# A change to a kernel

A Trainium2 kernel in raw Bass. Each change is traced through the code before it is run; then its result is given, and at the end why.

## The inputs

From the reference program:

~~~python
kernel_name = 'mk_vit_tower_postln_d4_tok_img256_r4_822c09'
~~~

The reference program's inputs, by name, type and shape:

~~~text
x: float32 [16, 3, 96, 96]
L0_tok_W: float32 [64, 768]
L0_tok_b: float32 [64]
L0_attn_ln_w: float32 [64]
L0_attn_ln_b: float32 [64]
L0_attn_Wu: float32 [64, 128]
L0_attn_bu: float32 [128]
L0_attn_Wv: float32 [64, 128]
L0_attn_bv: float32 [128]
L0_attn_Wbase: float32 [64, 128]
L0_attn_bbase: float32 [128]
L0_attn_q_w: float32 [1, 128]
L0_attn_q_b: float32 [1, 128]
L0_attn_k_w: float32 [1, 128]
L0_attn_k_b: float32 [1, 128]
L0_attn_w_rel: float32 [2047]
L0_attn_Wo: float32 [128, 64]
L0_attn_bo: float32 [64]
L0_ffn_gate_w: float32 [64, 8]
L0_ffn_gate_b: float32 [8]
L0_ffn_w1: float32 [8, 64, 256]
L0_ffn_b1: float32 [8, 256]
L0_ffn_w2: float32 [8, 256, 64]
L0_ffn_b2: float32 [8, 64]
L1_attn_nu_log: float32 [64]
L1_attn_theta_log: float32 [64]
L1_attn_gamma_log: float32 [64]
L1_attn_B_re: float32 [64, 64]
L1_attn_B_im: float32 [64, 64]
L1_attn_C_re: float32 [64, 64]
L1_attn_C_im: float32 [64, 64]
L1_ffn_router_w: float32 [8, 64]
L1_ffn_w1: float32 [8, 64, 64]
L1_ffn_b1: float32 [8, 64]
L1_ffn_w2: float32 [8, 64, 64]
L1_ffn_b2: float32 [8, 64]
L2_attn_Wq: float32 [64, 64]
L2_attn_Wk: float32 [64, 64]
L2_attn_Wv: float32 [64, 64]
L2_attn_Wo: float32 [64, 64]
L2_ffn_gamma: float32 [64]
L2_ffn_beta: float32 [64]
L2_ffn_Wr: float32 [64, 8]
L2_ffn_br: float32 [8]
L2_ffn_W1: float32 [8, 64, 128]
L2_ffn_b1: float32 [8, 128]
L2_ffn_W2: float32 [8, 128, 64]
L2_ffn_b2: float32 [8, 64]
L3_attn_W: float32 [64, 64]
L3_ffn_W1: float32 [64, 256]
L3_ffn_b1: float32 [256]
L3_ffn_Wg: float32 [256, 8]
L3_ffn_bg: float32 [8]
L3_ffn_Wd: float32 [8, 256, 64]
L3_ffn_bd: float32 [8, 64]
~~~

## The kernel

This version passes the check below. Parts that the changes do not touch are left out, as marked.

~~~python
from contextlib import ExitStack
import numpy as np
import concourse.bass as bass
from concourse import mybir
ALU = mybir.AluOpType
ACT = mybir.ActivationFunctionType
AX = mybir.AxisListType.X
F32 = mybir.dt.float32
BF16 = mybir.dt.bfloat16
I32 = mybir.dt.int32
P = 128
IMAGES, SIDE, PATCH, CHANNELS = 16, 96, 16, 3
POS = (SIDE // PATCH) ** 2
TOK = IMAGES * POS
D = 64
HALF = TOK // 2
TT, NT = 96, HALF // 96
PER = IMAGES // 2
IN_K = CHANNELS * PATCH * PATCH // P
E = 8
CAP = -(-5 * TOK // (4 * E))
# ... lines 22 to 24 left out
QT = 5
# ... lines 26 to 32 left out
PI = float(np.pi)
WIDTHS = [
    ("tok_w", IN_K * D), ("tok_b_row", P), ("bv_row", P), ("ln_w", 1), ("ln_b", 1),
    ("nu", 1), ("theta", 1), ("gamma_log", 1),
# ... lines 37 to 43 stand in the diff
    ("router_w", 2 * E), ("b1_1", E // 2), ("w1_1", E // 2 * P),
    ("wq2", P), ("wk", P), ("wv2", D),
    ("gam2", 1), ("bet2", 1), ("Wr", 2 * E), ("br", E), ("b1_2", E), ("w1_2", E * P),
    ("W3", P), ("b1_3", 2), ("w1_3", 2 * P), ("Wg", 2 * E), ("bg", E), ("Wd", 2 * E * D),
# ... lines 48 to 54 left out
GROUPS = {"tok": ("tok_w", "gamma_log"), "a0": ("bu", "bo_row"), "f0": ("gate_w", "w1_0"), "f0b": ("w2_0", "w2_0"),
          "cen": ("lru_c1", "b2_2"), "r1": ("lru_b1", "w1_1"), "r2": ("wq2", "w1_2"), "r3": ("W3", "Wd")}
CONST_WIDTHS = [("ident", P), ("ident2", P), ("centre", P), ("mean", 2), ("rope_c", POS), ("rope_s", POS), ("sign", 1),
# ... lines 58 to 64 left out
BCONST_WIDTHS = [("ones_tri", 2 * TT), ("ident", P), ("id2", D), ("selk", (QT + 1) * P), ("slot_base", 2 * NT * E)]
# ... lines 66 to 72 left out
SLOT_STEP = 1024
SAT = 3.3895313892515355e38
LIMIT_A = 2.0 ** -64
LIMIT_B = 0.5 * (1 + 2.0 ** -20) * 2.0 ** 64 / SAT
# ... lines 77 to 84 stand in the diff
proj_base proj_base_sw proj_v proj_u silu_base silu_v silu_u rope_tab rope_in q_ready k_ready qk_done kern_ready ctx_done uc_ready
logits exp_in exp_out onehot counted comb_split comb_turned comb_t ctf_ready gates z_done act_out gated y_done
guarded
lru_u lru_w
# ... lines 89 to 93 left out
def tower(nc, patches, weights, consts, bconsts, sels, maskk, iota, rows0, bias3, scratch, out):
    with ExitStack() as ctx:
        def sb(name, shape, dt=F32):
            return ctx.enter_context(nc.sbuf_tensor(name, shape, dt))
        S = {n: ctx.enter_context(nc.semaphore(n)) for n in SEMS}
# ... lines 99 to 103 left out
        def w(name, rows=P, r0=0):
            a, b = OFF[name]
            return WT[r0:r0 + rows, a:b]
        def c(name, rows=P, r0=0):
            a, b = COFF[name]
            return CT[r0:r0 + rows, a:b]
        def cb(name, rows=P, r0=0):
            a, b = BOFF[name]
            return BT[r0:r0 + rows, a:b]
# ... lines 113 to 120 left out
        ones = sb("ones", [P, HALF])
# ... lines 122 to 125 left out
        QP, QS, KP, KS = (sb(n, [P, TOK]) for n in ("qp", "qs", "kp", "ks"))
        QF, KF = sb("q_rot", [P, TOK]), sb("k_rot", [P, TOK])
        ST, KT = sb("s_biased", [P, 8, POS]), sb("kernel_T", [P, 8, POS])
        UC = sb("u_ctx", [P, TOK])
# ... lines 130 to 132 left out
        m6 = [sb(f"gate_col{i}", [P, 2 * NT]) for i in range(6)]
# ... lines 134 to 142 left out
        HG = sb("hidden_gated", [P, GRING, 2, HALF])
        DT = HR[0:CAP, :, :, :]
        IN_X, SLOTS = 4, E * CAP
        x_flat, g_flat = X[:, :, :].rearrange("p k t -> p (k t)"), HG[:, :, :, :].rearrange("p g h n -> p (g h n)")
# ... lines 147 to 153 stand in the diff
        XD = sb("x0_slots", [P, SLOTS // 2])
        HD = [[x[:, 0:4 * CAP] for x in pair] for pair in ((U, B1), (B2, UC))]
        YP, YN = (x[0:CAP, 0:E * D].rearrange("p (s f) -> p s f", s=2) for x in (KS, QP))
        YS = QF[0:CAP, 0:E * D].rearrange("p (e d) -> p e d", d=D)
        PB = QS[:, 0:HALF]
# ... lines 159 to 210 left out
        PS = ctx.enter_context(nc.psum_tensor("ps", [P, 8, 512], F32))
        ZA, ZB, G, YB, MB = 0, 2, 4, 6, 7
        def two(bank, rows=P, r0=0):
            return PS[r0:r0 + rows, bank:bank + 2, 0:HALF]
        def flat2(bank, n, rows=P):
            return PS[0:rows, bank:bank + 2, :].rearrange("p b f -> p (b f)")[:, 0:n]
        def halves(ap):
            return ap.rearrange("p (h n) -> p h n", h=2)
        psY = PS[:, YB, 0:HALF]
        psVar = PS[0:TT, G, 0:2 * NT]
        psBC = PS[:, G + 1, 0:HALF]
# ... lines 222 to 225 left out
        def cols(t):
            return slice(t * TT, (t + 1) * TT)
# ... lines 228 to 230 left out
        def key_rows(engine, part, h):
            at = 64 + part * IMAGES + h * PER
            engine.dma_start(KB[at:at + PER, :], kp3[:, part, h * NT * D:(h + 1) * NT * D]).then_inc(S["k_bcast"], 16)
# ... lines 234 to 237 left out
        def rows(h):
            return slice(h * 64, h * 64 + 64)
        def img(b):
            return (b % 2) * 64, b // 2
        FFN = {1: E // 2, 2: E}
# ... lines 243 to 257 stand in the diff
            return engine.tensor_scalar(DT[:, e, :, :].rearrange("p h n -> p (h n)"), token_ids(),
                                        c("slot_id", CAP)[:, e:e + 1], None, ALU.is_equal)
        block = ctx.enter_context(nc.Block())
        @block.sync
        def _(sp):
            def load(group, sem):
                a, b = OFF[GROUPS[group][0]][0], OFF[GROUPS[group][1]][1]
                sp.dma_start(WT[:, a:b], weights[:, a:b]).then_inc(S[sem], 16)
            load("tok", "tok_w")
            for k in range(IN_K):
                sp.dma_start(X[:, k, :], patches[k]).then_inc(S[f"patch{k}"], 16)
            sp.dma_start(CT[:, :], consts).then_inc(S["const"], 16)
            load("a0", "w_a0")
            load("cen", "w_cen")
# ... lines 272 to 279 stand in the diff
            load("r1", "w_r1")
            sp.dma_start(KB[112:120, :], maskk).then_inc(S["maskk"], 16)
            sp.wait_ge(S["zero3"], 3)
            sp.dma_start(BR[0:65:32, :], bias3).then_inc(S["bias3"], 16)
            for g in ("r2", "r3"):
                load(g, "w_" + g)
            for part in range(3):
                sp.wait_ge(S["k_parts"], part + 1)
                key_rows(sp, part, 0)
            for q in range(FT):
                if q < FT - 1:
                    sp.wait_ge(S["out_act"], q + 1)
                else:
                    sp.wait_ge(S["out_dve"], 1)
                if q == 0:
                    for h in range(2):
                        sp.dma_start(out[h * HALF + 2 * P:(h + 1) * HALF, :], O[32 * h:32 * h + 32, 0, :])\
                            .then_inc(S["stored"], 16)
                else:
                    at = ((q - 1) // 2) * HALF + ((q - 1) % 2) * P
                    sp.dma_start(out[at:at + P, :], O[:, q, :]).then_inc(S["stored"], 16)
            sp.wait_ge(S["stored"], 6 * 16)
        @block.gpsimd
        def _(pool):
# ... lines 304 to 311 left out
            fills = [(eps[:, 0:1], EPS), (eps[:, 1:2], EPS * EPS), (ones[:, :], 1.0), (SC[:, :, :, :], NEG), (PR[:, :, :, :], 0.0), (VB[:, :, :, :], 0.0),
# ... lines 313 to 321 left out
            hi = float(np.float32(6.28125))
            link(pool.tensor_scalar(par[:, 4:5], par[:, 7:8], -hi, par[:, 2:3], ALU.mult, ALU.add))
            link(pool.tensor_scalar(par[:, 4:5], par[:, 7:8], -(2 * PI - hi), par[:, 4:5], ALU.mult, ALU.add))
# ... lines 325 to 334 left out
            pool.tensor_tensor(RT[:, 2, :], RT[:, 2, :], RT[:, 3, :], ALU.add).then_inc(S["rope_tab"], 1)
# ... lines 336 to 339 left out
            link(pool.tensor_scalar(ck[:, 1:2], tt1[:, 0:1], 1.0, None, ALU.add))
            known = 1
            while known < POS - 1:
# ... lines 343 to 350 left out
                link(pool.tensor_tensor(ck[:, new], ck[:, new], tt1[:, 0:n], ALU.subtract))
                link(pool.tensor_tensor(sk[:, new], sk[:, new], tt2[:, 0:n], ALU.add))
                known += n
            pool.tensor_scalar(Cin[:, :], ck[:, :], par[:, 3:4], None, ALU.mult).then_inc(S["lru_tab"], 1)
# ... lines 355 to 367 stand in the diff
                             cb("id2", 64).unsqueeze(1).to_broadcast([64, POS, D])).then_inc(S["idrep"], 1)
            pool.wait_ge(S["idrep"], 1)
            pool.tensor_copy(QB[64:120, :], cb("selk", 56, 64)).then_inc(S["idrep"], 1)
            pool.wait_ge(S["idrep"], 2)
            pool.wait_ge(S["w_r2"], 16)
            pool.tensor_scalar(WRG[:, :], w("Wr"), w("gam2"), None, ALU.mult).then_inc(S["wr_gam"], 1)
            for a, b, keys in CUT:
                pool.wait_ge(S["topped"], b * HEADS)
                pool.tensor_tensor(SE[:, a:b, :, 0:keys].rearrange("p j h s -> p (j h) s"),
                                   SC[:, a:b, :, 0:keys].rearrange("p j h s -> p (j h) s"),
                                   top[:, a:b, :, 0].rearrange("p j h -> p (j h)").unsqueeze(2)
                                   .to_broadcast([P, (b - a) * HEADS, keys]), ALU.subtract).then_inc(S["sub2"], 1)
            pool.wait_ge(S["top_sum"], 1)
            for n, (a, b, keys) in enumerate(CUT):
                pool.wait_ge(S["exp2_out"], n + 1)
                pool.tensor_tensor(SE[:, a:b, :, 0:keys].rearrange("p j h s -> p (j h) s"),
                                   SE[:, a:b, :, 0:keys].rearrange("p j h s -> p (j h) s"),
                                   d20[1][:, a * HEADS:b * HEADS].unsqueeze(2).to_broadcast([P, (b - a) * HEADS, keys]),
# ... lines 386 to 396 left out
        def _(pe):
            mm = pe.matmul
            def idle(n, bank):
                for _ in range(n):
                    mm(PS[:, bank, :], idle_in[:, 0:P], idle_in[:, :], start=True, stop=True)
            def variance(k):
                idle(2, ZA)
                pe.wait_ge(S["sq"], k + 1)
                for t in range(NT):
                    last = mm(psVar[:, 2 * t:2 * t + 2], SQ[:, cols(t)], c("mean"),
                              start=True, stop=True)
                last.then_inc(S["var"], 1)
            def broadcast(dst, at):
                for t in range(NT):
                    for h in range(2):
                        last = mm(dst[rows(h), cols(t)], RS[:, at + 2 * t + h:at + 2 * t + h + 1].to_broadcast([TT, D]),
                                  c("ident", TT)[:, 0:TT], start=True, stop=True)
                last.then_inc(S["bc"], 1)
            def spread(k):
                bank = {1: YB, 4: MB}.get(k, ZA)
                idle(0 if k in (1, 3, 4) else 3, bank)
# ... lines 418 to 426 left out
            def ffn(n, src):
# ... lines 428 to 431 left out
                def up(ch):
                    z = ZA if ch % 2 == 0 else ZB
                    if ch >= 2:
                        pe.wait_ge(S["act_out"], BASE[n] + ch - 1)
                    for h in range(2):
                        last = mm(PS[:, z + h, 0:HALF], w1[rows(h), ch, :], src[rows(h), :], start=True, stop=True)
                    last.then_inc(S["z_done"], 1)
# ... lines 439 to 450 left out
                def bias2(start):
                    pe.wait_ge(S["ctf_ready"], n)
                    mm(psY, w(f"b2_{n}"), CTF[:, :], start=start, stop=False, skip_group_check=True)
                early = {1: 4, 2: 5}[n]
                for ch in range(early):
                    up(ch)
                pe.wait_ge(S["comb_split"], n)
                for t in range(NT):
                    last = pe.transpose(psCT[:, cols(t)], comb3[:, 2 * t:2 * t + 2, :].rearrange("p i e -> p (i e)"),
                                        cb("ident", TT)[:, 0:TT])
# ... lines 461 to 463 left out
                if n == 2:
                    up(5)
# ... lines 466 to 477 left out
                else:
                    gate(0, G)
                    up(6)
                    up(7)
                    pe.wait_ge(S["hp"], 6)
                    residual("ident")
# ... lines 484 to 497 left out
                    for ch in range(4, chunks):
                        down(ch)
            def experts0():
# ... lines 501 to 517 stand in the diff
                    return last
                def up(s):
                    pe.wait_ge(S["xd_in"], s + 1)
                    for r in range(2):
                        for ch in range(2):
                            for g in range(2):
# ... lines 524 to 539 stand in the diff
                    last.then_inc(S["ys_done"], 1)
                def bring_back(s):
                    pe.wait_ge(S["ys_in"], s + 1)
# ... lines 543 to 554 stand in the diff
                tri = cb("ones_tri", TT).rearrange("p (a t) -> p a t", a=2)
                mm(psN, tri[0:1, 0, :], cb("slot_base", 1).rearrange("p (i e) -> p i e", e=E),
                   start=True, stop=False, skip_group_check=True)
                mm(psN, tri[:, 1, :], ohb[:, :, :], start=False, stop=False, skip_group_check=True)
                for k in range(2 * NT - 1):
                    later = 2 * NT - 1 - k
                    last = mm(psN[:, k + 1:2 * NT, :], tri[:, 0, :],
# ... lines 562 to 597 stand in the diff
            pe.wait_ge(S["still"], 1)
            idle(6, ZA)
            pe.wait_ge(S["filled"], 3)
            pe.wait_ge(S["tok_w"], 16)
            for j in range(2):
                mm(PS[:, ZB + j, :].rearrange("p (a e) -> p a e", a=4), ones[:, 0:P],
                   w("bv_row").unsqueeze(1).to_broadcast([P, 4, P]), start=True, stop=False, skip_group_check=True)
            pe.wait_ge(S["rows_c"], 2)
            mm(psY, w("tok_b_row"), ones[:, :], start=True, stop=False, skip_group_check=True)
            tokw = w("tok_w").rearrange("p (k d) -> p k d", k=IN_K)
            for k in range(IN_K):
                pe.wait_ge(S[f"patch{k}"], 16)
                for h in range(2):
                    last = mm(PS[rows(h), YB, 0:HALF], tokw[:, k, :], X[:, k, h * HALF:(h + 1) * HALF],
                              start=False, stop=(k == IN_K - 1), skip_group_check=True)
# ... lines 613 to 617 left out
            idle(3, ZA)
            pe.wait_ge(S["xn"], 1)
            for bank, name, sem in ((ZA, "Wbase", "proj_base"), (G, "Wbase_sw", "proj_base_sw")):
                for h in range(2):
                    last = mm(PS[:, bank + h, 0:HALF], w(name)[rows(h), :], XN[rows(h), :], start=True, stop=True)
                last.then_inc(S[sem], 1)
            for b8 in range(PER):
                r0 = (b8 % 2) * 64
                for h in range(2):
                    last = mm(PS[r0:r0 + POS, ZB + h, (b8 // 2) * P:(b8 // 2 + 1) * P],
                              XN[rows(h), b8 * POS:(b8 + 1) * POS], w("Wv")[rows(h), :],
                              start=False, stop=True, skip_group_check=True)
            last.then_inc(S["proj_v"], 1)
            for h in range(2):
                last = mm(PS[:, YB + h, 0:HALF], w("Wu")[rows(h), :], XN[rows(h), :], start=True, stop=True)
            last.then_inc(S["proj_u"], 1)
            pe.wait_ge(S["silu_base"], 2)
            idle(4, G)
            pe.wait_ge(S["k_ready"], 1)
            idle(3, G)
            pe.wait_ge(S["rope_tab"], 5)
            for n, part in enumerate((QP, QS)):
                pe.wait_ge(S["q_ready"], n + 1)
                by_parity = part[:, :].rearrange("p (q a n) -> p a q n", a=2, n=POS)
                for a in range(2):
                    mm(PS[a * 64:a * 64 + POS, ZA, 0:HALF].rearrange("p (q n) -> p q n", n=POS), RT[:, 2, :],
                       by_parity[:, a], start=(n == 0), stop=False, skip_group_check=True)
                for b in range(IMAGES):
                    r0, q = img(b)
                    last = mm(PS[r0:r0 + POS, ZA, q * POS:(q + 1) * POS], KF[:, b * POS:(b + 1) * POS],
                              part[:, b * POS:(b + 1) * POS], start=False, stop=(n == 1), skip_group_check=True)
            last.then_inc(S["qk_done"], 1)
            pe.wait_ge(S["silu_u"], 1)
            pe.wait_ge(S["hp"], 1)
            residual("ident")
            idle(1, G)
# ... lines 654 to 661 left out
            mm(psY, w("bo_row"), ones[:, :], start=False, stop=False, skip_group_check=True)
            idle(1, MB)
            pe.wait_ge(S["uc_ready"], 1)
            for h in range(2):
                last = mm(PS[rows(h), YB, 0:HALF], w("Wo"), UC[:, h * HALF:(h + 1) * HALF],
                          start=False, stop=True, skip_group_check=True)
# ... lines 668 to 670 left out
            pe.wait_ge(S["w_f0"], 16)
            logits(0, XC, w("gate_w"))
            for t in range(NT):
                last = pe.transpose(PS[0:TT, ZA, t * P:(t + 1) * P], XC[:, cols(t)], c("ident"))
            last.then_inc(S["x0_t"], 1)
            spread(1)
            experts0()
            residual("ident")
            idle(2, ZA)
            pe.wait_ge(S["guarded"], 1)
            mm(psY, c("centre"), RY[:, :], start=False, stop=True, skip_group_check=True).then_inc(S["acc"], 1)
            variance(2)
            spread(2)
            pe.wait_ge(S["w_r1"], 16)
            pe.wait_ge(S["hp"], 3)
            for bank, name in ((ZA, "lru_b1"), (ZB, "lru_b2")):
                for h in range(2):
                    last = mm(PS[:, bank + h, 0:HALF], w(name)[rows(h), :], HP[rows(h), :], start=True, stop=True)
                last.then_inc(S["lru_u"], 1)
            pe.wait_ge(S["cen_c"], 1)
            residual("ident")
            idle(9, MB)
            for which, (name, src) in enumerate((("lru_c1", WC), ("lru_c2", WS))):
                pe.wait_ge(S["lru_w"], which + 1)
                for h in range(2):
                    last = mm(PS[rows(h), YB, 0:HALF], w(name), src[:, h * HALF:(h + 1) * HALF],
                              start=False, stop=(which == 1), skip_group_check=True)
# ... lines 698 to 702 left out
            pe.wait_ge(S["hp"], 4)
# ... lines 704 to 707 left out
            for t in range(NT):
                last = mm(PS[0:TT, ZA, t * P:(t + 1) * P], XC[:, cols(t)], w("wk"), start=True, stop=True)
            last.then_inc(S["k_done"], 1)
            spread(4)
            pe.wait_ge(S["hp"], 5)
            for h in range(2):
                last = mm(PS[:, ZB + h, 0:HALF], w("wq2")[rows(h), :],
                          HP[rows(h), :].rearrange("p (b n) -> p n b", n=POS), start=True, stop=True)
                last = mm(PS[:, ZB + h, HALF:320], w("wq2")[rows(h), :],
                          HP[rows(h), :].rearrange("p (b n) -> p n b", n=POS)[:, 8 * LAST:POS], start=True, stop=True)
            last.then_inc(S["q_done"], 1)
            for b8 in range(PER):
                for hp in range(2):
                    for h in range(2):
                        last = mm(PS[hp * 64:hp * 64 + POS, G + h, b8 * 32:(b8 + 1) * 32],
                                  HP[rows(h), b8 * POS:(b8 + 1) * POS],
                                  w("wv2")[rows(h), hp * 32:(hp + 1) * 32], start=True, stop=True)
            last.then_inc(S["v2_done"], 1)
            residual("ident")
            mm(PS[0:TT, MB, 0:E], w("bet2", 64).to_broadcast([64, TT]), w("Wr", 64)[:, 0:E], start=True, stop=True)\
                .then_inc(S["wr_bet_mm"], 1)
            idle(6, ZA + 1)
# ... lines 730 to 793 left out
            mm(psY, w("wo2"), CX[:, :], start=False, stop=True, skip_group_check=True).then_inc(S["acc"], 1)
# ... lines 795 to 808 left out
            pe.wait_ge(S["hp"], 7)
# ... lines 810 to 841 left out
            pe.wait_ge(S["hp"], 8)
# ... lines 843 to 860 left out
            def bias(q, a=0, b=D):
                mm(y3(q, a, b), one3[:, 0:n3(q)], BD3[:, a * E:b * E], start=True, stop=False, skip_group_check=True)
            def part(q, ch, a=0, b=D):
                return mm(y3(q, a, b), tok3(q, ch), wd[:, ch, a * E:b * E], start=False, stop=(ch == 1),
                          skip_group_check=True)
# ... lines 866 to 893 left out
        def _(act):
# ... lines 895 to 899 left out
            def square(k, sem, count):
                act.wait_ge(S[sem], count)
                if k == 4:
                    act.activation(in_strips(SQ[:, :]), strips(psY), ACT.Square).then_inc(S["sq"], 1)
                else:
                    act.activation(SQ[:, :], psY, ACT.Square).then_inc(S["sq"], 1)
# ... lines 906 to 909 left out
                act.activation(SD[0:TT, 0:2 * NT], psVar, ACT.Sqrt, bias=eps[0:TT, 0:1]).then_inc(S["sd"], 1)
# ... lines 911 to 914 left out
            def hidden(n, func, chunk):
                for ch in chunk:
                    at = BASE[n] + ch
                    act.wait_ge(S["z_done"], at + 1)
                    if at >= RING:
                        act.wait_ge(S["gated"], at - RING + 1)
                    act.activation(HR[:, at % RING, :, :], two(ZA if ch % 2 == 0 else ZB), func,
                                   bias=w(f"b1_{n}")[:, ch:ch + 1]).then_inc(S["act_out"], 1)
# ... lines 923 to 936 left out
            act.activation(halves(B1[:, :]), two(ZA), ACT.Silu, bias=w("bbase")).then_inc(S["silu_base"], 1)
            act.wait_ge(S["proj_base_sw"], 1)
            act.activation(halves(B2[:, :]), two(G), ACT.Silu, bias=w("bbase_sw")).then_inc(S["silu_base"], 1)
            act.wait_ge(S["silu_base"], 2)
            for dst, src, nm_ in ((QP, B1, "q_%s"), (QS, B2, "q_%s_sw")):
                act.activation(dst[:, :], src[:, :], ACT.Identity, bias=w(nm_ % "b"), scale=w(nm_ % "w"))\
# ... lines 943 to 947 left out
            act.activation(halves(U[:, :]), two(YB), ACT.Silu, bias=w("bu")).then_inc(S["silu_u"], 1)
            table(ACT.Sqrt)
            square(1, "acc", 2)
            act.wait_ge(S["x0_t"], 1)
            act.wait_ge(S["rs"], 2)
            for t in range(NT):
                for h in range(2):
                    act.activation(XK[:, h * NT + t, :], PS[0:TT, ZA, t * P + h * D:t * P + (h + 1) * D], ACT.Copy,
                                   scale=RS[:, 2 * t + h:2 * t + h + 1]).then_inc(S["x0_ready"], 1)
# ... lines 957 to 959 left out
            act.wait_ge(S["slot_b"], 1)
            act.activation(SLB[:, :, :], two(ZB), ACT.Copy).then_inc(S["slot_in"], 1)
            table(ACT.Sqrt)
            act.wait_ge(S["xd_done"], 1)
            for s in range(2):
                act.activation(XD[:, 2 * s * CAP:2 * (s + 1) * CAP], psD[:, 2 * s * CAP:2 * (s + 1) * CAP], ACT.Copy)\
# ... lines 966 to 973 stand in the diff
            square(3, "acc", 4)
            table(ACT.Gelu)
            act.wait_ge(S["w_r1"], 16)
            act.wait_ge(S["exp_in"], 2)
            act.activation(m6[2][0:TT, :], m6[1][0:TT, :], ACT.Tanh, scale=0.5).then_inc(S["exp_out"], 1)
            hidden(1, ACT.Gelu, range(E // 2))
# ... lines 980 to 986 left out
            act.activation(q2b[:, :], qres[0:64, :], ACT.Copy).then_inc(S["q_mid"], 1)
            act.activation(QA[64:128, :], qres[64:128, :], ACT.Copy).then_inc(S["q_low"], 1)
            act.wait_ge(S["v2_done"], 1)
            for hp in range(2):
                for h in range(2):
                    act.activation(VB[hp * 64:hp * 64 + POS, :, h * PER:(h + 1) * PER, hp * DH:(hp + 1) * DH],
                                   PS[hp * 64:hp * 64 + POS, G + h, 0:256].rearrange("p (b a d) -> p a b d", a=2, d=DH),
                                   ACT.Copy).then_inc(S["v2_ready"], 1)
            act.wait_ge(S["late_keys"], 1)
            act.activation(SC[0:96, LAST, :, HALF_KEYS:POS],
                           PS[0:96, MB, 0:HEADS * HALF_KEYS].rearrange("p (h s) -> p h s", h=HEADS), ACT.Copy)\
# ... lines 998 to 1005 left out
            act.activation(PT[:, 1, :], flat2(ZB, QT * P), ACT.Copy).then_inc(S["prob2_copied"], 1)
            act.wait_ge(S["ctx2_done"], 1)
            act.activation(CX[:, :].rearrange("p (b n) -> p b n", n=POS),
                           PS[:, MB, 0:PER * SPAD].rearrange("p (b n) -> p b n", n=SPAD)[:, :, 0:POS],
                           ACT.Copy).then_inc(S["ctx2_ready"], 1)
# ... lines 1011 to 1015 left out
            act.activation(m6[2][0:TT, :], m6[1][0:TT, :], ACT.Tanh, scale=0.5).then_inc(S["exp_out"], 1)
# ... lines 1017 to 1021 left out
            act.activation(XT[:, :], PS[:, ZB, 0:HALF], ACT.Copy).then_inc(S["x3_ready"], 1)
            act.wait_ge(S["h3_t"], 1)
            act.activation(HB[:, :, :].rearrange("p b d -> p (b d)"), flat2(G, PER * P, POS), ACT.Copy)\
# ... lines 1025 to 1036 left out
            for ch in range(2):
                act.wait_ge(S["z_done"], CHUNKS + ch + 1)
                for dst, a, b in ((HH[:, ch, 0:4 * P], 0, 2 * P), (HH[:, ch, 4 * P:TOK], 2 * P, HALF)):
                    act.activation(halves(dst), two(ZA if ch == 0 else ZB)[:, :, a:b], ACT.Gelu,
                                   bias=w("b1_3")[:, ch:ch + 1]).then_inc(S["h3_ready"], 1)
            act.wait_ge(S["logits3_T"], 1)
            act.activation(LT[:, :], PS[:, MB, 0:P + 64], ACT.Copy).then_inc(S["logits3_in"], 1)
# ... lines 1044 to 1047 left out
            act.activation(YM[0:64, 0, :, E], PS[0:64, YB, 0:D], ACT.Copy).then_inc(S["hres_in"], 1)
# ... lines 1049 to 1056 left out
            def root3(a, b):
                act.wait_ge(S["ss"], b)
                act.activation(SD[:, a:b], ss[:, a:b], ACT.Sqrt, bias=eps[:, 0:1], scale=1.0 / D).then_inc(S["sd"], 1)
            def out3(q):
                p = 64 if q == 0 else P
                act.activation(O[0:p, q, :], R[0:p, q, :], ACT.Copy, scale=m6[5][0:p, q:q + 1]).then_inc(S["out_act"], 1)
# ... lines 1063 to 1075 left out
        def _(dve):
# ... lines 1077 to 1085 left out
            def centre_rows(a, parts, groups, sem):
# ... lines 1087 to 1089 left out
                dve.scalar_tensor_tensor(x, sums, -1.0 / D, x, ALU.mult, ALU.add).then_inc(S[sem], 1)
            def variance(k):
                dve.wait_ge(S["sq"], k + 1)
                if k == 4:
                    dve.tensor_copy(in_strips(XC[:, :]), strips(psY)).then_inc(S["xc"], 1)
                else:
                    dve.tensor_copy(XC[:, :], psY).then_inc(S["xc"], 1)
# ... lines 1097 to 1099 left out
            def normalise(k, dst, sem, spread=psBC):
                dve.wait_ge(S["bc"], k + 1 if k < 5 else k + 2)
                dve.tensor_tensor(dst, XC[:, :], spread, ALU.mult).then_inc(S[sem], 1)
# ... lines 1103 to 1118 left out
            def top2(n):
# ... lines 1120 to 1124 left out
                dve.tensor_tensor(m6[1][0:p, :], best[0:p, :, 1], best[0:p, :, 0], ALU.subtract).then_inc(S["exp_in"], 1)
# ... lines 1126 to 1155 left out
            def gate_hidden(n):
                for ch in range(FFN[n]):
                    at = BASE[n] + ch
                    dve.wait_ge(S["act_out"], at + 1)
                    if at >= GRING:
                        dve.wait_ge(S["y_done"], at - GRING + 1)
                    dve.wait_ge(S["gates"], at + 1)
# ... lines 1163 to 1180 left out
            dve.wait_ge(S["hp"], 1)
            dve.tensor_scalar(XN[:, :], QF[:, 0:HALF], w("ln_w"), w("ln_b"), ALU.mult, ALU.add).then_inc(S["xn"], 1)
# ... lines 1183 to 1200 left out
            dve.tensor_tensor(KF[:, :], KP[:, :], KS[:, :], ALU.add).then_inc(S["k_ready"], 1)
# ... lines 1202 to 1207 left out
            link(dve.scalar_tensor_tensor(ST[:, :, :], s8, 1.0 / MPE,
                                          w("bias_rel").unsqueeze(1).to_broadcast([P, 8, POS]), ALU.mult, ALU.add))
# ... lines 1210 to 1215 left out
            step(dve.tensor_reduce(csum[:, 0:cen_n], cen, AX, ALU.add))
# ... lines 1217 to 1221 left out
            dve.scalar_tensor_tensor(cen, csum[:, 0:cen_n].unsqueeze(2).to_broadcast([P, cen_n, D]), -1.0 / D, cen,
                                     ALU.mult, ALU.add).then_inc(S["cen_c"], 1)
            def router(n, scaled):
# ... lines 1225 to 1229 left out
                if n == 0:
                    link(dve.tensor_tensor(lg[0:p, :, :], lg[0:p, :, :],
                                           w("gb0", p).unsqueeze(1).to_broadcast([p, k, E]), ALU.add))
                if n == 2:
                    link(dve.tensor_tensor(lg[0:p, :, :], psL, RS[:, 2 * NT:4 * NT].unsqueeze(2).to_broadcast([p, k, E]),
                                           ALU.mult))
                    link(dve.tensor_tensor(lg[0:p, :, :], lg[0:p, :, :],
                                           BRC[:, :].unsqueeze(1).to_broadcast([p, k, E]), ALU.add))
# ... lines 1238 to 1241 left out
            def experts0():
                k = 2 * NT
                count = t8[1][0:TT, :, :]
                dve.wait_ge(S["counted"], 1)
                link(dve.tensor_tensor(count, psN, ohb[:, :, :], ALU.mult))
# ... lines 1247 to 1264 stand in the diff
                    step(dve.tensor_scalar(YN[:, s, :], psS[s], 0.0, -SAT, ALU.min, ALU.max))
                    sync()
                    dve.tensor_tensor(staged(YS[:, :, :].rearrange("p e d -> p (e d)"))[:, s], YP[:, s, :].rearrange("p (g f) -> p g f", g=2),
# ... lines 1268 to 1279 stand in the diff
                dve.wait_ge(S["back"], 1)
                step(dve.tensor_tensor(RY[:, :], psBack, PB[:, :], ALU.mult))
                step(dve.tensor_scalar(nf[:, :], psBack, LIMIT_A, LIMIT_B, ALU.mult, ALU.mult))
                sync()
# ... lines 1284 to 1287 left out
            link(dve.tensor_reduce(m6[0][0:TT, :], lg[0:TT, :, :], AX, ALU.max))
            top_first(None, lg, m6[0], t8[1], m6[1], TT, 2 * NT)
            dve.tensor_tensor(in_order(ohb[:, :, :]), by_tile(t8[1][0:TT, :, :]), by_tile(col(m6[1], TT, 2 * NT)), ALU.is_equal)\
               .then_inc(S["onehot"], 1)
            dve.tensor_tensor(t8[0][0:TT, :, :], lg[0:TT, :, :], col(m6[0], TT, 2 * NT), ALU.subtract)\
               .then_inc(S["exp_in"], 1)
            normalise(1, HP[:, :], "hp")
            experts0()
            variance(2)
            normalise(2, HP[:, :], "hp")
# ... lines 1298 to 1300 left out
            def over_images(tab):
                return tab[:, :].unsqueeze(1).unsqueeze(1).to_broadcast([P, 2, 8, POS])
# ... lines 1303 to 1306 left out
            link(dve.tensor_tensor(ua[:, :], ua[:, :], ub[:, :], ALU.add))
            link(dve.tensor_tensor_scan(wst[:, :], rr[:, :], ua[:, :], 0.0, ALU.mult, ALU.add))
# ... lines 1309 to 1312 left out
            normalise(3, HP[:, :], "hp")
# ... lines 1314 to 1321 left out
            link(dve.tensor_tensor(by_half(k1f[:, :]), psK, RS[:, 0:2 * NT].rearrange("p (t h) -> p h t", h=2)
                                   .unsqueeze(3).to_broadcast([TT, 2, NT, D]), ALU.mult))
            dve.tensor_copy(kp3[:, 0, :], k1f[:, :]).then_inc(S["k_parts"], 1)
            dve.wait_ge(S["bc"], 5)
            dve.tensor_tensor(strips(HP[:, :]), in_strips(XC[:, :]), in_strips(psBC), ALU.mult).then_inc(S["hp"], 1)
# ... lines 1327 to 1338 left out
            dve.tensor_tensor(BRC[:, :], PS[0:TT, MB, 0:E], w("br", TT), ALU.add).then_inc(S["wr_bet"], 1)
# ... lines 1340 to 1383 left out
            dve.tensor_scalar(XN[:, :], XN[:, :], w("gam2"), w("bet2"), ALU.mult, ALU.add).then_inc(S["xn"], 1)
# ... lines 1385 to 1413 left out
            def centre_wd(ch):
                dve.scalar_tensor_tensor(wd[:, ch], wd_sums[:, ch].unsqueeze(1).to_broadcast([P, D, E]), -1.0 / D,
                                         wd[:, ch], ALU.mult, ALU.add).then_inc(S["wd_c"], 1)
# ... lines 1417 to 1428 left out
            dve.tensor_tensor(t8[0][:, 0:FT, :], lg[:, 0:FT, :], col(m6[0], P, FT), ALU.subtract).then_inc(S["exp_in"], 1)
# ... lines 1430 to 1433 left out
            dve.tensor_tensor(comb[:, 0:FT, :], t8[2][:, 0:FT, :], col(m6[3], P, FT), ALU.mult).then_inc(S["comb3_done"], 1)
# ... lines 1435 to 1451 left out
            def rstd3(n, a, b):
                dve.wait_ge(S["sd"], 10 + n)
                dve.reciprocal(m6[5][:, a:b], SD[:, a:b]).then_inc(S["rs"], 1)
# ... lines 1455 to 1469 left out
def _constants():
    cst = np.zeros((P, CCOLS), np.float32)
    bcs = np.zeros((P, BCOLS), np.float32)
    def put(dst, off, name, a, r0=0):
        s, e = off[name]
        dst[r0:r0 + a.shape[0], s:e] = a.reshape(a.shape[0], -1)
# ... lines 1476 to 1492 left out
    slot = np.arange(QT * P)
# ... lines 1494 to 1510 left out
    sels = np.concatenate([sel1.reshape(8 * E, -1), sel2.reshape(8 * E, -1)], 1)
    bf = mybir.dt.np(BF16)
    return cst, bcs.astype(bf), sels.astype(bf), np.ascontiguousarray(mask).astype(bf)
def _pack(i):
    pk = np.zeros((P, WCOLS), np.float32)
    def put(name, a, r0=0):
        s, e = OFF[name]
        pk[r0:r0 + a.shape[0], s:e] = a.reshape(a.shape[0], -1)
    def col(name, a):
        put(name, a.reshape(-1, 1))
# ... lines 1521 to 1528 left out
    def over(name, a):
        put(name, np.tile(a.reshape(1, -1), (P, 1)))
    def swap(a):
        return np.concatenate([a[..., 64:], a[..., :64]], -1)
    put("tok_w", i["L0_tok_W"].T.reshape(IN_K, P, D).transpose(1, 0, 2))
    put("tok_b_row", np.tile(i["L0_tok_b"], 2).reshape(1, -1))
    both("ln_w", i["L0_attn_ln_w"].reshape(-1, 1))
    both("ln_b", i["L0_attn_ln_b"].reshape(-1, 1))
    both("nu", i["L1_attn_nu_log"].reshape(-1, 1))
    both("theta", i["L1_attn_theta_log"].reshape(-1, 1))
    both("gamma_log", i["L1_attn_gamma_log"].reshape(-1, 1))
    put("bv_row", i["L0_attn_bv"].reshape(1, -1))
# ... lines 1541 to 1550 left out
    at = np.arange(POS)
    both("bias_rel", i["L0_attn_w_rel"][MPE - 1 + at[:, None] - at[None, :]])
    put("Wo", i["L0_attn_Wo"])
    put("bo_row", np.tile(i["L0_attn_bo"], 2).reshape(1, -1))
    def parts(name, b2):
# ... lines 1556 to 1561 stand in the diff
    put("w2_0", i["L0_ffn_w2"].reshape(2 * E, P, D).transpose(1, 0, 2))
    cr, ci = i["L1_attn_C_re"].T, i["L1_attn_C_im"].T
    put("lru_c1", np.concatenate([cr, ci]))
    put("lru_c2", np.concatenate([ci, cr]))
    put("w2_1", i["L1_ffn_w2"].reshape(E // 2, P, D).transpose(1, 0, 2))
    parts("b2_1", i["L1_ffn_b2"])
    diag("wo2", i["L2_attn_Wo"].T)
    put("w2_2", i["L2_ffn_W2"].transpose(1, 0, 2))
    parts("b2_2", i["L2_ffn_b2"])
    br, bi = i["L1_attn_B_re"].T, i["L1_attn_B_im"].T
    both("lru_b1", np.concatenate([br, bi], 1))
    both("lru_b2", np.concatenate([bi, br], 1))
    diag("router_w", i["L1_ffn_router_w"].T)
    put("b1_1", i["L1_ffn_b1"].reshape(E // 2, P).T)
    both("w1_1", i["L1_ffn_w1"].transpose(1, 0, 2).reshape(D, E // 2 * P))
    both("wq2", np.concatenate([i["L2_attn_Wq"].T, i["L2_attn_Wq"].T], 1))
    diag("wk", i["L2_attn_Wk"].T)
    both("wv2", i["L2_attn_Wv"].T.reshape(D, 2, 2, DH).transpose(0, 2, 1, 3).reshape(D, D))
    both("gam2", i["L2_ffn_gamma"].reshape(-1, 1))
    both("bet2", i["L2_ffn_beta"].reshape(-1, 1))
    diag("Wr", i["L2_ffn_Wr"])
    over("br", i["L2_ffn_br"])
    put("b1_2", i["L2_ffn_b1"].T)
    both("w1_2", i["L2_ffn_W1"].transpose(1, 0, 2).reshape(D, E * P))
    diag("W3", i["L3_attn_W"])
    put("b1_3", i["L3_ffn_b1"].reshape(2, P).T)
    both("w1_3", i["L3_ffn_W1"])
    put("Wg", i["L3_ffn_Wg"].reshape(2, P, E).transpose(1, 0, 2))
# ... lines 1590 to 1598 stand in the diff
    i = {k: np.asarray(v) for k, v in inputs.items()}
    side = SIDE // PATCH
    x = i["x"].reshape(IMAGES, CHANNELS, side, PATCH, side, PATCH).transpose(1, 3, 5, 0, 2, 4)
    cst, bcs, sels, mask = _constants()
    arrays = {
        "patches": np.ascontiguousarray(x.reshape(IN_K, P, TOK)),
        "weights": _pack(i),
        "consts": cst,
        "bconsts": bcs,
        "sels": sels,
# ... lines 1609 to 1615 stand in the diff
    args = [nc.dram_tensor(n, a.shape, mybir.dt.from_np(a.dtype), kind="ExternalInput").ap()
            for n, a in arrays.items()]
    scratch = nc.dram_tensor("k_scratch", (3, TOK, D), BF16, kind="Internal").ap()
    out = nc.dram_tensor("out_0", (TOK, D), F32, kind="ExternalOutput").ap()
    tower(nc, *args, scratch, out)
    r = run(nc, [arrays], core_ids=[0])
    return r.results[0]["out_0"].reshape(IMAGES, POS, D)
~~~

## The check

Each version is built for the chip and then run in the instruction-level simulator with its race detector on. The run must end, and the outputs must be finite and agree with the reference within bounds. A version can fail by a data race, a semaphore race, a deadlock, NaN or inf, wrong values, a read of memory that it has not written, or a refusal by the build. The simulator fills memory that was never written with NaN and refuses most reads of bytes that still belong to an earlier tile.

## Change 1, to the kernel above

~~~diff
--- before.py
+++ after.py
@@ -37,7 +37,7 @@
     ("bu", 1), ("bbase", 1), ("bbase_sw", 1),
     ("q_w", 1), ("q_b", 1), ("q_w_sw", 1), ("q_b_sw", 1), ("k_w", 1), ("k_b", 1), ("k_w_sw", 1), ("k_b_sw", 1),
     ("Wu", P), ("Wbase", P), ("Wbase_sw", P), ("Wv", P), ("bias_rel", POS), ("Wo", D), ("bo_row", P),
-    ("gate_w", 2 * E), ("gb0", E), ("w1_0", E * P),
+    ("gate_w", 2 * E), ("gb0", E), ("b1_0", 2 * E), ("w1_0", E * P),
     ("w2_0", 2 * E * D),
     ("lru_c1", D), ("lru_c2", D), ("w2_1", E // 2 * D), ("b2_1", P), ("wo2", P), ("w2_2", E * D), ("b2_2", P),
     ("lru_b1", P), ("lru_b2", P),
@@ -77,8 +77,8 @@
 SEMS = """tok_w const bconst sels maskk patch0 patch1 patch2 patch3 patch4 patch5
 w_a0 w_f0 w_f0b w_cen w_r1 w_r2 w_r3
 zero3 rows_c wo_c cen_c wr_gam wr_bet_mm wr_bet rows_zero still topped replaced filled idrep
-iota0 rows0 x0_t x0_ready slot slot_b slot_in disp_dve disp_pool xd_done xd_in z0 h0_dve h0_act ys_done ys_in
-put_dve put_pool gate0 gate0_b gate0_in back
+iota0 rows0 x0_t x0_ready slot slot_b slot_in disp xd_done xd_in z0 h0_dve h0_act ys_done ys_in
+put gate0 gate0_b gate0_in back
 acc sq xc var sd rs bc hp xn
 dve_step act_step pool_step
 lru_exp lru_ang lru_sin lru_tab
@@ -147,7 +147,7 @@
         DS = [x_flat[0:TT, i * SLOTS:(i + 1) * SLOTS] for i in range(IN_X)] \
             + [g_flat[0:TT, i * SLOTS:(i + 1) * SLOTS] for i in range(2 * NT - IN_X)]
         IO = sb("slot_iota", [TT, SLOTS])
-        BR0 = sb("bias0_rows", [33, E * D])
+        BR0 = sb("bias0_row", [1, E * D])
         XK = sb("x0_tok", [TT, 2 * NT, D])
         slot = sb("slot_of_token", [TT, 2 * NT])
         SLB = KP[:, :].rearrange("p (h n) -> p h n", h=2)
@@ -243,15 +243,14 @@
         BASE = {1: 0, 2: E // 2}
         CHUNKS = E // 2 + E
         GATE_AT = {1: [G, ZA, ZB, G], 2: [G, ZA, G, ZB, ZA, G, ZB, ZA]}
-        PUT_DVE, PUT_POOL = [0, 1, 4, 3, 6], [5, 2, 7]
-        POOL_TILE = 2 * NT - 1
-        def putter(e):
-            return ("put_dve", PUT_DVE.index(e) + 1) if e in PUT_DVE else ("put_pool", PUT_POOL.index(e) + 1)
         def staged(x):
             return x.rearrange("p (g s f) -> p s g f", g=2, s=2)
         psD = PS[:, G, 0:SLOTS // 2]
         psS = [PS[0:CAP, bank, 0:4 * D] for bank in (MB, G + 1)]
         psBack = PS[:, G, 0:HALF]
+        def bias0(s, g, j):
+            at = 2 * (4 * g + 2 * s) + j
+            return w("b1_0")[:, at:at + 1]
         def token_ids():
             return SLB[0:CAP, :, :].rearrange("p h n -> p (h n)")
         def put_rows(engine, e):
@@ -272,8 +271,7 @@
             load("f0", "w_f0")
             sp.dma_start(BT[:, :], bconsts).then_inc(S["bconst"], 16)
             sp.dma_start(IO[:, :], iota).then_inc(S["iota0"], 16)
-            sp.dma_start(BR0[0:4, :], rows0[0:4, :]).then_inc(S["rows0"], 16)
-            sp.dma_start(BR0[32:33, :], rows0[4:5, :]).then_inc(S["rows0"], 16)
+            sp.dma_start(BR0[:, :], rows0).then_inc(S["rows0"], 16)
             sp.wait_ge(S["rows_zero"], 4)
             sp.dma_start(SL[0:8 * E, :], sels).then_inc(S["sels"], 16)
             load("f0b", "w_f0b")
@@ -355,13 +353,6 @@
             pool.tensor_scalar(Sin[:, :], sk[:, :], par[:, 3:4], c("sign"), ALU.mult, ALU.mult).then_inc(S["lru_tab"], 1)
             pool.tensor_scalar(Cout[:, :], ck[:, :], c("sign"), None, ALU.mult).then_inc(S["lru_tab"], 1)
             pool.tensor_scalar(Sout[:, :], sk[:, :], -1.0, None, ALU.mult).then_inc(S["lru_tab"], 1)
-            pool.wait_ge(S["iota0"], 16)
-            pool.wait_ge(S["slot"], 1)
-            pool.tensor_scalar(DS[POOL_TILE], IO[:, :], slot[:, POOL_TILE:POOL_TILE + 1], None, ALU.is_equal)\
-                .then_inc(S["disp_pool"], 1)
-            pool.wait_ge(S["slot_in"], 1)
-            for e in PUT_POOL:
-                put_rows(pool, e).then_inc(S["put_pool"], 1)
             gates32(1)
             pool.wait_ge(S["bconst"], 16)
             pool.tensor_copy(KB[0:64, :].rearrange("p (s e) -> p s e", s=POS),
@@ -501,17 +492,8 @@
                 w1 = w("w1_0").rearrange("p (e c f) -> p e c f", c=2, f=P)
                 w2 = w("w2_0").rearrange("p (e c d) -> p e c d", c=2, d=D)
                 slots = SLOTS // 2
-                def before_up(s):
-                    for g in range(2):
-                        mm(PS[:, 2 * s + g, 0:4 * CAP].rearrange("p (j n) -> p j n", j=4),
-                           BR0[0:4, (2 * s + g) * P:(2 * s + g + 1) * P],
-                           c("ident")[0:4, 0:4].unsqueeze(2).to_broadcast([4, 4, CAP]),
-                           start=True, stop=False, skip_group_check=True)
                 def dispatch(i):
-                    if i == POOL_TILE:
-                        pe.wait_ge(S["disp_pool"], 1)
-                    else:
-                        pe.wait_ge(S["disp_dve"], i + 1)
+                    pe.wait_ge(S["disp"], i + 1)
                     for g in range(2):
                         last = mm(psD[rows(g), :], XK[:, i, :], DS[i][:, g * slots:(g + 1) * slots],
                                   start=(i == 0), stop=(i == 2 * NT - 1), skip_group_check=True)
@@ -524,16 +506,16 @@
                                 j = 2 * r + ch
                                 last = mm(PS[:, 2 * s + g, j * CAP:(j + 1) * CAP], w1[rows(g), 2 * s + r, ch, :],
                                           XD[rows(g), (2 * s + r) * CAP:(2 * s + r + 1) * CAP],
-                                          start=False, stop=True, skip_group_check=True)
+                                          start=True, stop=True)
                     last.then_inc(S["z0"], 1)
                 def before_down(s):
-                    mm(psS[s].rearrange("p (g f) -> p g f", g=2), ones[32:33, 0:CAP], staged(BR0[32:33, :])[:, s],
+                    mm(psS[s].rearrange("p (g f) -> p g f", g=2), ones[0:1, 0:CAP], staged(BR0[:, :])[:, s],
                        start=True, stop=False, skip_group_check=True)
                 def down(s):
-                    for g in range(2):
-                        pe.wait_ge(S["h0_act" if g == 0 else "h0_dve"], s + 1)
-                        for r in range(2):
+                    for r in range(2):
+                        for g in range(2):
                             e = 4 * g + 2 * s + r
+                            pe.wait_ge(S["h0_act" if g == 0 else "h0_dve"], 4 * s + 2 * r + 2)
                             for ch in range(2):
                                 last = mm(psS[s][:, (2 * g + r) * D:(2 * g + r + 1) * D], HD[s][g][:, (2 * r + ch) * CAP:(2 * r + ch + 1) * CAP], w2[:, e, ch, :],
                                           start=False, stop=(ch == 1), skip_group_check=True)
@@ -543,12 +525,13 @@
                     for g in range(2):
                         for r in range(2):
                             e = 4 * g + 2 * s + r
-                            sem, count = putter(e)
-                            pe.wait_ge(S[sem], count)
+                            pe.wait_ge(S["put"], 4 * s + 2 * g + r + 1)
                             for h in range(2):
                                 last = mm(psBack[rows(h), :], YS[:, e, :], DT[:, e, h, :],
                                           start=(s == g == r == 0), stop=(s == g == r == 1), skip_group_check=True)
                     return last
+                pe.wait_ge(S["rows0"], 16)
+                before_down(1)
                 idle(4, YB)
                 pe.wait_ge(S["bconst"], 16)
                 pe.wait_ge(S["onehot"], 1)
@@ -562,36 +545,29 @@
                               ohb[:, k, :].unsqueeze(1).to_broadcast([TT, later, E]),
                               start=False, stop=(later == 1), skip_group_check=True)
                 last.then_inc(S["counted"], 1)
-                pe.wait_ge(S["rows0"], 32)
-                pe.wait_ge(S["x0_ready"], 2 * NT)
-                before_up(0)
+                idle(2, YB)
                 pe.wait_ge(S["slot"], 1)
+                before_down(0)
                 for h in range(2):
                     for t in range(NT):
                         i = h * NT + t
                         last = mm(PS[:, ZB + h, cols(t)], slot[:, i:i + 1].to_broadcast([TT, P]), c("ident", TT)[:, 0:TT],
                                   start=True, stop=True)
                 last.then_inc(S["slot_b"], 1)
-                for i in range(3):
-                    dispatch(i)
-                before_down(0)
-                dispatch(3)
-                dispatch(4)
-                pe.wait_ge(S["slot_in"], 1)
-                before_up(1)
-                dispatch(5).then_inc(S["xd_done"], 1)
-                up(0)
-                up(1)
+                pe.wait_ge(S["x0_ready"], 2 * NT)
+                for i in range(2 * NT):
+                    last = dispatch(i)
+                last.then_inc(S["xd_done"], 1)
                 pe.wait_ge(S["gate0"], 1)
                 for t in range(NT):
                     for h in range(2):
                         last = mm(psBC[rows(h), cols(t)], m6[3][0:TT, 2 * t + h:2 * t + h + 1].to_broadcast([TT, D]),
                                   c("ident", TT)[:, 0:TT], start=True, stop=True)
                 last.then_inc(S["gate0_b"], 1)
+                up(0)
+                up(1)
                 pe.wait_ge(S["w_f0b"], 16)
                 down(0)
-                pe.wait_ge(S["gate0_in"], 1)
-                before_down(1)
                 down(1)
                 bring_back(0)
                 bring_back(1).then_inc(S["back"], 1)
@@ -966,8 +942,9 @@
                    .then_inc(S["xd_in"], 1)
             for s in range(2):
                 act.wait_ge(S["z0"], s + 1)
-                act.activation(HD[s][0], PS[:, 2 * s, 0:4 * CAP], ACT.Relu)\
-                   .then_inc(S["h0_act"], 1)
+                for j in range(4):
+                    act.activation(HD[s][0][:, j * CAP:(j + 1) * CAP], PS[:, 2 * s, j * CAP:(j + 1) * CAP], ACT.Relu,
+                                   bias=bias0(s, 0, j)).then_inc(S["h0_act"], 1)
             act.wait_ge(S["gate0_b"], 1)
             act.activation(PB[:, :], psBC, ACT.Copy).then_inc(S["gate0_in"], 1)
             square(2, "acc", 3)
@@ -1247,18 +1224,21 @@
                 dve.tensor_reduce(slot[:, :], count, AX, ALU.add).then_inc(S["slot"], 1)
                 dve.wait_ge(S["slot"], 1)
                 dve.wait_ge(S["iota0"], 16)
-                for i in range(POOL_TILE):
-                    dve.tensor_scalar(DS[i], IO[:, :], slot[:, i:i + 1], None, ALU.is_equal).then_inc(S["disp_dve"], 1)
+                for i in range(2 * NT):
+                    dve.tensor_scalar(DS[i], IO[:, :], slot[:, i:i + 1], None, ALU.is_equal).then_inc(S["disp"], 1)
                 dve.wait_ge(S["exp_out"], 1)
                 link(dve.tensor_reduce(m6[2][0:TT, :], ex[0:TT, :, :], AX, ALU.add))
                 dve.reciprocal(m6[3][0:TT, :], m6[2][0:TT, :]).then_inc(S["gate0"], 1)
                 dve.wait_ge(S["slot_in"], 1)
-                def put(n):
-                    put_rows(dve, PUT_DVE[n]).then_inc(S["put_dve"], 1)
+                def put(s):
+                    for g in range(2):
+                        for r in range(2):
+                            put_rows(dve, 4 * g + 2 * s + r).then_inc(S["put"], 1)
                 def relu(s):
                     dve.wait_ge(S["z0"], s + 1)
-                    dve.tensor_scalar(HD[s][1], PS[:, 2 * s + 1, 0:4 * CAP], 0.0, None,
-                                      ALU.max).then_inc(S["h0_dve"], 1)
+                    for j in range(4):
+                        dve.tensor_scalar(HD[s][1][:, j * CAP:(j + 1) * CAP], PS[:, 2 * s + 1, j * CAP:(j + 1) * CAP],
+                                          bias0(s, 1, j), 0.0, ALU.add, ALU.max).then_inc(S["h0_dve"], 1)
                 def finite(s):
                     dve.wait_ge(S["ys_done"], s + 1)
                     step(dve.tensor_scalar(YP[:, s, :], psS[s], 0.0, SAT, ALU.max, ALU.min))
@@ -1268,12 +1248,9 @@
                                       YN[:, s, :].rearrange("p (g f) -> p g f", g=2),
                                       ALU.add).then_inc(S["ys_in"], 1)
                 put(0)
+                relu(0)
+                relu(1)
                 put(1)
-                put(2)
-                relu(0)
-                put(3)
-                relu(1)
-                put(4)
                 finite(0)
                 finite(1)
                 dve.wait_ge(S["gate0_in"], 1)
@@ -1556,6 +1533,7 @@
         diag(name, np.tile(b2, (4, 1)))
     diag("gate_w", i["L0_ffn_gate_w"])
     over("gb0", i["L0_ffn_gate_b"])
+    put("b1_0", i["L0_ffn_b1"].reshape(2 * E, P).T)
     w10 = i["L0_ffn_w1"].transpose(1, 0, 2).reshape(D, 2, E * P)
     put("w1_0", w10[:, 0])
     put("w1_0", w10[:, 1], 64)
@@ -1590,9 +1568,6 @@
     over("bg", i["L3_ffn_bg"])
     put("Wd", i["L3_ffn_Wd"].reshape(E, 2, P, D).transpose(2, 1, 3, 0))
     return pk
-def _rows0(b1, b2):
-    by_bank = b1.reshape(2, 2, 2, 2, P).transpose(2, 3, 1, 0, 4)
-    return np.concatenate([by_bank.reshape(4, 4 * P), b2.reshape(1, E * D)], 0).astype(np.float32)
 def kernel(**inputs):
     import concourse.bacc as bacc
     from concourse.bass_utils import run_bass_kernel_spmd as run
@@ -1609,7 +1584,7 @@
         "maskk": mask,
         "iota": np.tile((SLOT_STEP * np.arange(E)[:, None] + np.arange(CAP)[None, :] + 1).reshape(1, -1), (TT, 1))
         .astype(np.float32),
-        "rows0": _rows0(i["L0_ffn_b1"], i["L0_ffn_b2"]),
+        "rows0": i["L0_ffn_b2"].reshape(1, -1),
         "bias3": np.tile(i["L3_ffn_bd"].T.reshape(1, -1), (3, 1)).astype(np.float32),
     }
     nc = bacc.Bacc("TRN2", target_bir_lowering=False, num_devices=1)
~~~

### Trace

1. Hunks in order.
- WIDTHS: `("b1_0", 2 * E)` is added inside group f0.
- SEMS: `disp` and `put` replace the dve/pool pairs.
- `BR0` goes from `[33, E * D]` to `[1, E * D]`.
- The `putter` tables go; `bias0(s, g, j)` is added.
- sync: one DMA for rows0, so the semaphore ends at 16.
- gpsimd: one dispatch tile and three `put_rows` are removed, with their waits.
- PE: `before_up` is gone, `up` uses start=True, `down` has new counts, `bring_back` waits on `put`. `before_down(1)` moves to the head of experts0, `before_down(0)` moves to after `slot`, and the waits on `slot_in` and `gate0_in` are gone.
- ACT: four Relu instructions with bias per s. DVE: four add/max per s, six dispatch tiles, eight puts.
- Host: packs b1_0; rows0 is only b2.

2. Constants. TOK = 16*36 = 576, HALF = 288, NT = 3, CAP = ceil(2880/32) = 90, SLOTS = 720, D = 64, E = 8. Banks: ZA 0-1, ZB 2-3, G 4, G+1 5, YB 6, MB 7. `psS[0]` is bank 7, rows 0:90, columns 0:256. `psS[1]` is bank 5 (G+1), rows 0:90, columns 0:256. `psBC = PS[:, G + 1, 0:HALF]` is bank 5, all rows, columns 0:288. `psD` and `psBack` are in bank 4.

3. Is the bias column indexing right? `at = 2 * (4 * g + 2 * s) + j` with j = 2r+ch gives 2e+ch for e = 4g+2s+r. For s=1, g=1, j=3 it is 15, the last of 16 columns. Host: `reshape(2 * E, P).T` puts expert e, chunk ch in column 2e+ch. These match. Group f0 runs from gate_w to w1_0, so the column arrives with w_f0. PE waited for w_f0 before its up matmuls, and ACT and DVE wait on `z0` behind them, so the read is ordered.

4. rows0. The host array is (1, 512), BR0 is [1, 512], one DMA gives 16, and the PE waits for 16. `ones[0:1, 0:CAP]` and `staged(BR0[:, :])[:, s]` both lie on partition 0, K = 1. The output is [90, 2, 128]. Shapes agree.

5. Counts. ACT gives h0_act 4 per s. In `down(0)`, r=0 waits 2 (j=0,1 done) and r=1 waits 4; in `down(1)` the waits are 6 and 8. The chunks used are 2r and 2r+1, so each count covers them. h0_dve has the same shape. `put` goes s, g, r; `bring_back` waits 4s+2g+r+1: 1, 2, 3, 4, then 5 to 8. The order agrees. `disp`: DVE gives 6, `dispatch(i)` waits i+1, last 6.

6. Does start=True in `up` harm neighbours? Four column ranges j*90 share a bank. The Trainium skill's PSUM page says that a first matmul clears bits, not data, over the bank. Each range is written once with nothing to add, so the data stay. `up(1)` on banks 2-3 overwrites the slot broadcast that ACT reads into SLB. It waits `xd_in` 2, incremented by ACT after the SLB copy, and dispatch output is read by ACT later still on its FIFO. That access is ordered without the removed wait on `slot_in`.

7. Now bank 5. PE order: `before_down(1)` (bank 5, start=True), psN, `before_down(0)` (bank 7), slot broadcast (2-3), dispatch (4), then the gate broadcast `mm(psBC[rows(h), cols(t)], ..., start=True, stop=True)` over bank 5, rows 0:128, columns 0:288, then `up`, `down(0)`, `down(1)`. Does the bias row written first survive? The broadcast covers rows 0:90 and columns 0:256 entirely, with start=True, so b2 for s=1 is overwritten with gate values. `down(1)` then accumulates with start=False where bits are set, onto the gates. So s=1 experts get gate plus product, without b2. That is a finite, wrong sum.

8. Who reads bank 5 meanwhile? ACT: after all eight Relus it waits `gate0_b` 1 and runs `act.activation(PB[:, :], psBC, ACT.Copy)`, which increments `gate0_in`. The old PE code had `pe.wait_ge(S["gate0_in"], 1)` before touching bank 5 again; it is removed. In the new PE code `down(1)` waits h0_act 6 for its first matmul and 8 at most. ACT increments number 8 comes before the PB copy, not after it. h0_dve comes from DVE, which reaches its gate0_in wait only after both `finite` calls. `w_f0b` says nothing about ACT. So no path leads from the PB copy to the `down(1)` writes of psS[1].

9. Which way round could they run? The first `down(1)` matmul needs h0_act 6, while ACT still has j=2 and j=3 of s=1 and then the copy. PE writes into rows 0:90 columns 0:64 of bank 5 with the copy pending or running. PB would then hold gate plus products. The PSUM page also names this pair, a TensorE write against a ScalarE read on one bank and quadrant, as a collision. The race is unordered on every schedule.

10. The head of experts0 as well. DVE runs `normalise(1, HP[:, :], "hp")`, whose default `spread=psBC` reads bank 5, before its own experts0. PE issues `before_down(1)` with only a rows0 wait after `spread(1)`. The printed lines give no wait for `hp` 2 between them; the old first write of bank 5 followed `gate0`, which DVE gives after normalise. The lines of `spread` are left out, yet it must produce the data that normalise reads, so a wait there cannot cover that read. This is an earlier race on the same bank, DVE read against PE write.

11. Remaining places. `before_down(0)` writes bank 7 after `slot`; psN is left out, and DVE read it before giving `slot`. Pool loses its wait on slot_in and reaches gates32(1) earlier; those lines are partly left out, so nothing is claimed. BR0 keeps 2 KiB per partition, b1_0 adds 64 bytes.

12. Weighing. No deadlock is seen: every wait has its increments. Two unordered pairs are found on bank 5, perhaps not all: `before_down(1)` against normalise(1), and `down(1)` against the PB copy. The lost bias would also give wrong values, but only at the comparison after the run. The race detector meets the bank 5 conflict first. The forecast is a data race.

Verdict before the run: it fails with a data race (chance of passing: 2 in 100).

### Result

The version failed with a data race.

~~~text
PsumBankConflict: PSUM bank conflict (core 0): DVE READ(ps) and the earlier PE WRITE(ps) both use PSUM bank 5, partitions 0-31, and nothing orders them: the earlier instruction is PE instruction #147 and engine DVE is only synchronized with PE instructions through #144.
Prior Instruction I-432 :  PE Matmult wait:S[rows0]>=16 out=[dt.float32@ps_set+2560:[[4096, 90], [1, 256]]] in=[dt.float32@bias0_row_set+128:[[512, 1], [256, 2], [1, 128]], dt.float32@ones_set:[[288, 1], [1, 90]]] start_tensor_calc=True stop_tensor_calc=False tile_size=(32, 128) tile_position=(0, 0) 
Current Instruction I-1400 : DVE TensorTensor wait:S[bc]>=2 out=[dt.float32@h_set:[[288, 128], [1, 288]]] in=[dt.float32@centred_set:[[288, 128], [1, 288]], dt.float32@ps_set+2560:[[4096, 128], [1, 288]]] op=AluOpType.mult  update:S[hp]++1
~~~

## Trying a fix

Step 10 found this: I-432, PE #147, is `before_down(1)`; I-1400 is `normalise(1)` reading bank 5, with DVE synchronized only through #144. Steps 7 to 9 give two more faults there; issuing it after a restored `gate0_in` wait cures all three.

~~~diff
--- before.py
+++ after.py
@@ -532,5 +532,4 @@
                     return last
                 pe.wait_ge(S["rows0"], 16)
-                before_down(1)
                 idle(4, YB)
                 pe.wait_ge(S["bconst"], 16)
@@ -569,4 +568,6 @@
                 pe.wait_ge(S["w_f0b"], 16)
                 down(0)
+                pe.wait_ge(S["gate0_in"], 1)
+                before_down(1)
                 down(1)
                 bring_back(0)
~~~

The gate broadcast becomes the first write of bank 5 in `experts0`, behind `gate0` and so behind `normalise(1)`. The bias row follows the PB copy and survives into `down(1)`. ACT needs only `z0` 2 and `gate0_b`, both issued earlier, so the wait cannot deadlock. `before_down(0)` on bank 7 now has only `slot` behind it; left-out readers of that bank and the shorter Pool wait chain are the remaining risk. Chance of passing: 88 in 100.

The patched version passed the check.

The run confirms the patch as a whole; neither hunk was tried alone, and the patched version was not run on a chip. It cures the fault, and gives up the early s=1 bias row and the dropped `gate0_in` wait. "ACT needs only `z0` 2 and `gate0_b`" omits, among others, `slot_b` and `xd_done`, which PE gives earlier; lines 957 to 959 of ACT are left out, so the argument against a deadlock rests on them too. "Only `slot`" omits `rows0`, `bconst` and `onehot`. "First write of bank 5" guesses at `psN`, whose lines are left out.

## Why change 1 failed

PE writes and DVE reads of one bank and quadrant must be ordered; the Trainium skill's PSUM page says that overlap raises `PSUM_COLLISION` and that colliding readers mostly get wrong data. A chip is therefore exposed too: a write that lands first replaces factors with bias even without overlap. Before the change, the first printed write of bank 5 after the spread followed `gate0`, which DVE gives after its read.

The trace in hindsight. The forecast was right. Step 10 decided it: it names this exact pair and the missing `hp` 2 wait. Its claim that no wait in the left-out lines of `spread` could cover that read is too strong: a wait before the broadcast could not, but one after it could. The result shows that no such wait orders the pair.

Steps 7 and 9 misstate what `down(1)` leaves behind. Each start=True matmul of the gate broadcast clears the written bits of the whole bank on its quadrants, so after the last column tile only columns 192:288 have them set. In columns 0:192 the first product would overwrite the gates, and only columns 192:256 would hold gate plus product; in columns 0:64 the PB copy would meet products alone. The bias is lost either way.

Steps 7 to 9 name two more faults, neither reported: the gate broadcast erases the s=1 bias, and `down(1)` is unordered with the PB copy. The patched version has neither, since `before_down(1)` now follows both the broadcast and `gate0_in`. Their effect in the failing version was not run.

To carry over. When a bias-seeding matmul is moved earlier, list every alias of its PSUM bank, here at least `psBC` and `psS[1]`, and check that each earlier access by another engine to the quadrants it writes is ordered before it, directly or through other waits, and that no start=True write to those quadrants of the bank lands between the seed and its accumulation.
